# A change to a kernel

A Trainium2 kernel in Tile for eight cores. Each change is traced through the code before it is run; then its result is given, and at the end why.

## The reference

~~~python
import numpy as np
import jax
import jax.numpy as jnp
def _softmax(x, axis=-1):
    return jax.nn.softmax(x, axis=axis)
def _gelu(x):
    return jax.nn.gelu(x, approximate=True)
def _silu(x):
    return jax.nn.silu(x)
def _sigmoid(x):
    return jax.nn.sigmoid(x)
def _layernorm(x, axis=-1, eps=1e-5):
    m = jnp.mean(x, axis=axis, keepdims=True)
    v = jnp.var(x, axis=axis, keepdims=True)
    return (x - m) / jnp.sqrt(v + eps)
def _scatter_add(tgt, idx, src, axis=0):
    return tgt.at[idx].add(src)
def _segment_sum(src, seg, n):
    return jax.ops.segment_sum(src, seg, n)
kernel_name = 'mk_adj_resnorm_d2_adj_64_5a3f1b'
def setup_float32(seed: int = 0):
    np.random.seed(seed)
    _w = jnp.asarray
    def _rec_inputs():
        import jax
        import jax.numpy as jnp
        _gk = jax.random.key(0)
        x = -0.0001071 + 1.001 * jax.random.normal(jax.random.fold_in(_gk, 1), (8, 3000, 64), jnp.float32)
        _a = jax.random.bernoulli(jax.random.fold_in(_gk, 2), 0.00533333, (8, 3000, 3000))
        _af = _a.astype(jnp.float32)
        adj = _af
        return x, adj
    x, adj = _rec_inputs()
    def _L0_gnn_setup():
        import jax, jax.numpy as jnp
        import numpy as np
        B, N, F = (2, 3000, 64)
        H, OUT, ATT = (4, 16, 16)
        DENSITY = 0.01
        key = jax.random.key(0)
        ks = jax.random.split(key, 6)
        h = jax.random.normal(ks[0], (B, N, F), dtype=jnp.float32)
        a = (jax.random.uniform(ks[1], (B, N, N)) < DENSITY).astype(jnp.float32)
        glorot = lambda k, shape: jax.random.uniform(k, shape, jnp.float32, -1.0, 1.0) * jnp.sqrt(6.0 / (shape[-2] + shape[-1]))
        kernel = glorot(ks[2], (H, F, OUT))
        attention_kernel = glorot(ks[3], (H, F, ATT))
        attention_kernel_2 = glorot(ks[4], (H, F, ATT))
        bias = jax.random.normal(ks[5], (1, 1, H, OUT), dtype=jnp.float32) * 0.01
        return {'h': h, 'a': a, 'kernel': kernel, 'attention_kernel': attention_kernel, 'attention_kernel_2': attention_kernel_2, 'bias': bias}
    _L0_gnn_all = _L0_gnn_setup()
    _L0_gnn_in = {k: v for k, v in _L0_gnn_all.items() if k in ('kernel', 'attention_kernel', 'attention_kernel_2', 'bias', )}
    del _L0_gnn_all
    def _L1_gnn_setup():
        import jax, jax.numpy as jnp
        import numpy as np
        B, N, C = (8, 2048, 64)
        N_LAYERS = 3
        def _graph_conv(X, A, Wm, Ws, b):
            M = jnp.einsum('bnc,oc->bno', X, Wm)
            M = jnp.matmul(A, M)
            return M + jnp.einsum('bnc,oc->bno', X, Ws) + b
        key = jax.random.key(0)
        ks = jax.random.split(key, 2 + 3 * N_LAYERS)
        X = jax.random.normal(ks[0], (B, N, C), dtype=jnp.float32)
        A = jax.random.uniform(ks[1], (B, N, N), dtype=jnp.float32)
        inp = {'X': X, 'A': A}
        bound_w = np.sqrt(3.0) * (np.sqrt(2.0 / (1.0 + 5.0)) / np.sqrt(C))
        bound_b = 1.0 / np.sqrt(C)
        for l in range(N_LAYERS):
            inp[f'Wm{l}'] = jax.random.uniform(ks[2 + 3 * l], (C, C), minval=-bound_w, maxval=bound_w, dtype=jnp.float32)
            inp[f'Ws{l}'] = jax.random.uniform(ks[3 + 3 * l], (C, C), minval=-bound_w, maxval=bound_w, dtype=jnp.float32)
            inp[f'b{l}'] = jax.random.uniform(ks[4 + 3 * l], (C,), minval=-bound_b, maxval=bound_b, dtype=jnp.float32)
        return inp
    _L1_gnn_all = _L1_gnn_setup()
    _L1_gnn_in = {k: v for k, v in _L1_gnn_all.items() if k in ('Wm0', 'Ws0', 'b0', 'Wm1', 'Ws1', 'b1', 'Wm2', 'Ws2', 'b2', )}
    del _L1_gnn_all
    return {
        "x": x,
        "adj": adj,
        "L0_gnn_kernel": _L0_gnn_in["kernel"],
        "L0_gnn_attention_kernel": _L0_gnn_in["attention_kernel"],
        "L0_gnn_attention_kernel_2": _L0_gnn_in["attention_kernel_2"],
        "L0_gnn_bias": _L0_gnn_in["bias"],
        "L1_gnn_Wm0": _L1_gnn_in["Wm0"],
        "L1_gnn_Ws0": _L1_gnn_in["Ws0"],
        "L1_gnn_b0": _L1_gnn_in["b0"],
        "L1_gnn_Wm1": _L1_gnn_in["Wm1"],
        "L1_gnn_Ws1": _L1_gnn_in["Ws1"],
        "L1_gnn_b1": _L1_gnn_in["b1"],
        "L1_gnn_Wm2": _L1_gnn_in["Wm2"],
        "L1_gnn_Ws2": _L1_gnn_in["Ws2"],
        "L1_gnn_b2": _L1_gnn_in["b2"],
    }
def reference_float32(x, adj, L0_gnn_kernel, L0_gnn_attention_kernel, L0_gnn_attention_kernel_2, L0_gnn_bias, L1_gnn_Wm0, L1_gnn_Ws0, L1_gnn_b0, L1_gnn_Wm1, L1_gnn_Ws1, L1_gnn_b1, L1_gnn_Wm2, L1_gnn_Ws2, L1_gnn_b2):
    import jax
    import jax.numpy as jnp
    def _L0_gnn_ref(h, a, kernel, attention_kernel, attention_kernel_2, bias):
        import jax, jax.numpy as jnp
        import numpy as np
        B, N, F = (2, 3000, 64)
        H, OUT, ATT = (4, 16, 16)
        DENSITY = 0.01
        feats = jnp.einsum('bnf,hfo->bhno', h, kernel)
        f_self = jnp.einsum('bnf,hfd->hbnd', h, attention_kernel)
        f_other = jnp.einsum('bnf,hfd->hbdn', h, attention_kernel_2)
        a_h = a[None]
        scores = jnp.einsum('hbnd,hbdm->hbnm', f_self, f_other)
        masked = a_h * scores
        masked = jnp.where(masked >= 0, masked, 0.2 * masked)
        masked = masked / jnp.sqrt(jnp.float32(ATT))
        masked = masked + jnp.where(a_h == 0, jnp.float32(-1000000000.0), jnp.float32(0.0))
        attn = jax.nn.softmax(masked, axis=-1)
        attn = attn * jnp.where(a_h == 0, jnp.float32(0.0), jnp.float32(1.0))
        attn = jnp.transpose(attn, (1, 0, 2, 3))
        node_features = jnp.einsum('bhnm,bhmo->bhno', attn, feats)
        node_features = node_features + jnp.transpose(bias, (0, 2, 1, 3))
        node_features = jax.nn.relu(node_features)
        node_features = jnp.transpose(node_features, (0, 2, 1, 3))
        return node_features.reshape(-1, N, H * OUT)
    def _L1_gnn_ref(X, A, Wm0, Ws0, b0, Wm1, Ws1, b1, Wm2, Ws2, b2):
        import jax, jax.numpy as jnp
        import numpy as np
        B, N, C = (8, 2048, 64)
        N_LAYERS = 3
        def _graph_conv(X, A, Wm, Ws, b):
            M = jnp.einsum('bnc,oc->bno', X, Wm)
            M = jnp.matmul(A, M)
            return M + jnp.einsum('bnc,oc->bno', X, Ws) + b
        H = jax.nn.relu(_graph_conv(X, A, Wm0, Ws0, b0))
        H = jax.nn.relu(_graph_conv(H, A, Wm1, Ws1, b1))
        H = _graph_conv(H, A, Wm2, Ws2, b2)
        return H
    x = _layernorm(x + _L0_gnn_ref(x, adj, L0_gnn_kernel, L0_gnn_attention_kernel, L0_gnn_attention_kernel_2, L0_gnn_bias), axis=-1)
    x = _layernorm(x + _L1_gnn_ref(x, adj, L1_gnn_Wm0, L1_gnn_Ws0, L1_gnn_b0, L1_gnn_Wm1, L1_gnn_Ws1, L1_gnn_b1, L1_gnn_Wm2, L1_gnn_Ws2, L1_gnn_b2), axis=-1)
    return x
_drawn_inputs = setup_float32
def setup_float32(seed=0):
    import zlib
    import numpy as np
    out = dict(_drawn_inputs(seed))
    spreads = {}
    factors = {'L0_gnn_bias': 2.809, 'L1_gnn_b1': 7.972, 'L1_gnn_b2': 43.571}
    for name, (base, spread) in spreads.items():
        noise = np.random.default_rng([zlib.crc32(name.encode()), seed]).standard_normal(out[name].shape)
        drawn = base * np.exp(spread * noise) if base else spread * noise
        out[name] = jnp.asarray(drawn.astype(out[name].dtype))
    for name, factor in factors.items():
        out[name] = (out[name] * factor).astype(out[name].dtype)
    return out
def setup_inputs():
    return {k: jnp.asarray(v).astype(jnp.bfloat16) for k, v in setup_float32(0).items()}
def reference(**inputs):
    out = reference_float32(**{k: v.astype(jnp.float32) for k, v in inputs.items()})
    return jax.tree.map(lambda v: v.astype(jnp.bfloat16), out)
~~~

## The kernel

This version passes the check below. Lines that stand in the diff are not repeated here, as marked.

~~~python
import concourse.bass as bass
import concourse.tile as tile
from concourse import mybir
DT = mybir.dt
ALU = mybir.AluOpType
ACT = mybir.ActivationFunctionType
AX = mybir.AxisListType
PSUM = bass.MemoryType.PSUM
N = 3000
F = 64
H = 4
KT = 24
# ... lines 13 to 22 stand in the diff
    return {"x": (b, None, None), "adj": (b, None, None)}
# ... lines 24 to 44 stand in the diff
    x, adj = ins["x"], ins["adj"]
    out = outs[0]
    import contextlib
    es = contextlib.ExitStack()
    with es:
        cst = es.enter_context(tc.tile_pool(name="cst", bufs=1))
        atp = es.enter_context(tc.tile_pool(name="atp", bufs=1))
        AT = []
        for c, (r0, w) in enumerate(CH):
            AT.append(atp.tile([128, KT, w], bf, name=f"at{c}"))
        def load_at(c, pieces):
            r0, w = CH[c]
            for a, b in pieces:
                nc.sync.dma_start_transpose(AT[c][:, a:b, :], adj[0, r0:r0 + w, 128 * a:128 * b])
            nc.sync.dma_start_transpose(AT[c][:, 23:24, :], adj[0, r0:r0 + w, N - 128:N])
        xs = cst.tile([128, KT, F], bf, name="xs")
        nc.scalar.dma_start(xs[:, 0:4, :], x[0, 0:512, :].rearrange("(k p) f -> p k f", p=128))
        watt = cst.tile([64, 3, 4, 16], bf, name="watt")
        for i, nm in enumerate(["L0_gnn_attention_kernel", "L0_gnn_attention_kernel_2", "L0_gnn_kernel"]):
            nc.scalar.dma_start(watt[:, i, :, :], ins[nm].rearrange("h f d -> f h d"))
        nc.scalar.dma_start(xs[:, 4:23, :], x[0, 512:2944, :].rearrange("(k p) f -> p k f", p=128))
        nc.scalar.dma_start(xs[:, 23, :], x[0, N - 128:N, :])
        gb_b = cst.tile([128, 64], bf, name="gb_b")
        nc.scalar.dma_start(gb_b[:], ins["L0_gnn_bias"].rearrange("a b h o -> (a b) (h o)").to_broadcast([128, 64]))
        load_at(0, [(0, 2), (2, 4), (4, 8), (8, 12), (12, 18), (18, 23)])
        wl = cst.tile([64, 6, 64], bf, name="wl")
        for i, nm in enumerate(["Wm0", "Ws0", "Wm1", "Ws1", "Wm2", "Ws2"]):
            nc.sync.dma_start(wl[:, i, :], ins["L1_gnn_" + nm][:, :])
        bl_b = cst.tile([128, 3], bf, name="bl_b")
        for i in range(3):
            for r in range(2):
                nc.sync.dma_start(bl_b[64 * r:64 * r + 64, i:i + 1], ins[f"L1_gnn_b{i}"].rearrange("(c o) -> c o", o=1))
        V = cst.tile([128, KT, H, 32], bf, name="V")
        nc.vector.memset(V[:], 0.0)
        wpad = cst.tile([64, 2, H, 32], bf, name="wpad")
        nc.vector.memset(wpad[:], 0.0)
        ident = cst.tile([128, 128], bf, name="ident")
        nc.gpsimd.memset(ident[:], 0.0)
        nc.gpsimd.affine_select(out=ident[:], in_=ident[:], compare_op=ALU.not_equal, fill=1.0, base=0,
                                pattern=[[-1, 128]], channel_multiplier=1)
        identb = cst.tile([128, 128], bf, name="identb")
        nc.gpsimd.tensor_scalar(identb[:], ident[:], BIG, None, op0=ALU.mult)
# ... lines 87 to 93 stand in the diff
        nc.scalar.activation(warm[:], warm[:], ACT.Exp)
        for i in range(2):
            nc.vector.tensor_copy(wpad[:, i, :, 0:16], watt[:, i, :, :])
        cvec = cst.tile([128, 2], f32, name="cvec")
        nc.vector.reduce_sum(cvec[:, 1:2], ident[:].rearrange("p (h d) -> p d h", h=4)[:, 16, :], axis=AX.X)
# ... lines 99 to 106 stand in the diff
            FSs = {}
            def transposed_x(c):
                r0, w = CH[c]
                pt = psO.tile([128, 512], f32, name="O")
                for k in [k for k in range(KT) if chunk_of(k)[0] == c]:
                    o = chunk_of(k)[1]
                    nc.tensor.matmul(pt[0:64, o:o + 128], xs[:, k, :], ident[:], start=True, stop=True, skip_group_check=True)
                if c == 5:
                    nc.tensor.matmul(pt[0:64, 0:8], xs[:, 19, :], ident[:, 120:128], start=True, stop=True, skip_group_check=True)
                yield 2
                xT = gs.tile([64, 512], bf, name="ln_sq")
                nc.vector.tensor_copy(xT[:, 0:w], pt[0:64, 0:w])
                yield 2
                return xT
            def self_chunk(c, xT=None):
                w = CH[c][1]
                if xT is None:
                    xT = yield from transposed_x(c)
                pg = psO.tile([128, 512], f32, name="O")
                nc.tensor.matmul(pg[:, 0:w], wpad[:, 0, :, :].rearrange("p h d -> p (h d)"), xT[:, 0:w], start=True, stop=True)
# ... lines 127 to 132 stand in the diff
                    eng.tensor_scalar(FSs[c][:, h, 0:w], GS[:, 0:w], hm[:, h:h + 1], None, op0=ALU.mult)
                    yield 2
            def project(c):
                r0, w = CH[c]
                ks = [k for k in range(KT) if chunk_of(k)[0] == c]
                nb = len(ks)
                xT = yield from transposed_x(c)
                pg = psO.tile([128, 512], f32, name="O")
# ... lines 141 to 146 stand in the diff
                    nc.tensor.matmul(pv[:, j, :, :].rearrange("p h d -> p (h d)"), xT[:, o:o + 128],
                                     watt[:, 2, :, :].rearrange("p h d -> p (h d)"), start=True, stop=True, skip_group_check=True)
                yield 2
                for j in range(nb):
                    nc.vector.tensor_copy(V[:, ks[0] + j, :, 0:16], pv[:, j, :, :])
                if c == 5:
                    nc.vector.memset(V[0:64, 23, :, :], 0.0)
                    nc.vector.memset(V[64:DUP, 23, :, :], 0.0)
# ... lines 155 to 205 stand in the diff
                w = CH[c][1]
                if k == 0:
# ... lines 208 to 216 stand in the diff
                ks = [k for k in range(KT) if chunk_of(k)[0] == c]
                nb = len(ks)
                Osb = gs.tile([128, 512], f32, name="Osb")
                nc.vector.tensor_copy(Osb[:, 0:w], Os[c][:, 0:w])
                yield 3
                pO = Os[c][:].rearrange("p (b h o) -> p b h o", b=4, h=4)
                for j, k in enumerate(ks):
# ... lines 224 to 229 stand in the diff
                y = gs.tile([128, 4, F], f32, name="y")
                nc.vector.tensor_tensor(y[:, 0:nb].rearrange("p b (h o) -> p b h o", h=4), pO[:, 0:nb, :, 0:16],
                                        den[:, 0:nb].unsqueeze(3).to_broadcast([128, nb, 4, 16]), op=ALU.mult)
                eng = nc.vector if c == 5 else nc.gpsimd
                yf = y[:, 0:nb].rearrange("p b f -> p (b f)")
                eng.tensor_tensor(y[:, 0:nb], y[:, 0:nb], gb_b[:].unsqueeze(1).to_broadcast([128, nb, F]), op=ALU.add)
                eng.tensor_scalar(yf, yf, 0.0, None, op0=ALU.max)
                eng.tensor_tensor(y[:, 0:nb], y[:, 0:nb], xs[:, ks[0]:ks[0] + nb], op=ALU.add)
# ... lines 238 to 243 stand in the diff
            wait = 0
            def step():
                nonlocal wait
                if wait:
                    wait -= 1
                if work and not wait:
                    try:
                        wait = next(work[0]) or 0
# ... lines 252 to 258 stand in the diff
                        f(i - d)
# ... lines 260 to 267 stand in the diff
                    step()
                if i % 48 % 6 == 2 and i // 48 < 5:
                    c, a = i // 48 + 1, i % 48 // 6 * 3
                    r0, w = CH[c]
                    b = min(a + 3, 23)
                    nc.gpsimd.memset(AT[c][0:1, a:a + 3, 0:1], 0.0)
                    nc.sync.dma_start_transpose(AT[c][:, a:b, :], adj[0, r0:r0 + w, 128 * a:128 * b])
                    if b == 23:
                        nc.sync.dma_start_transpose(AT[c][:, 23:24, :], adj[0, r0:r0 + w, N - 128:N])
                if i % 48 == 20 and i // 48 < 5:
                    work.append(self_chunk(i // 48 + 1))
                j = i - LAG
                if j >= 0 and j % 2:
                    c, k = divmod(j // 2, KT)
# ... lines 282 to 365 stand in the diff
~~~

## The check

Each version is built for the chip and then run in the instruction-level simulator with its race detector on. The run must end, and the outputs must be finite and agree with the reference within bounds. A version can fail by a data race, a semaphore race, a deadlock, NaN or inf, wrong values, a read of memory that it has not written, or a refusal by the build. The simulator fills memory that was never written with NaN and refuses most reads of bytes that still belong to an earlier tile. Tile gives a tile its slot at its first write; tiles of one tag take their slots in the order in which the code first writes them, while other ready work may be reordered; a deadlock over slots is found when the kernel is built.

## Change 1, to the kernel above

~~~diff
--- before.py
+++ after.py
@@ -13,10 +13,10 @@
 BIG = 16256.0
 STARTS = [min(128 * k, N - 128) for k in range(KT)]
 CH = [(0, 512), (512, 512), (1024, 512), (1536, 512), (2048, 512), (2552, 448)]
-KINDS = "XXY"
-OFFSETS = (2, 2, 5, 7)
-EBUFS = {"X": 4, "Y": 3}
-UBUFS = {"X": 2, "Y": 2}
+KINDS = "XXW"
+OFFSETS = (2, 1, 6, 8)
+EBUFS = 5
+LIMIT = 1200.0
 DUP = STARTS[22] + 128 - STARTS[23]
 def input_shard_spec():
     b = ("core_a", "core_b", "hbm")
@@ -24,21 +24,21 @@
 def chunk_of(k):
     c = min(k // 4, 5)
     return c, STARTS[k] - CH[c][0]
-def layernorm(nc, pool, dst, y, nb, eng, mhalf):
-    s = pool.tile([128, 4], DT.float32, name="ln_s")[:, 0:nb]
+def layernorm(nc, pool, dst, y, nb, eng, mhalf, P=128):
+    s = pool.tile([P, 4], DT.float32, name="ln_s")[:, 0:nb]
     nc.vector.reduce_sum(s, y, axis=AX.X)
     nc.vector.tensor_scalar(s, s, 1.0 / F, None, op0=ALU.mult)
     yield
-    eng.tensor_tensor(y, y, s.unsqueeze(2).to_broadcast([128, nb, F]), op=ALU.subtract)
-    sq = pool.tile([128, 4, F], DT.float32, name="ln_sq")[:, 0:nb]
+    eng.tensor_tensor(y, y, s.unsqueeze(2).to_broadcast([P, nb, F]), op=ALU.subtract)
+    sq = pool.tile([P, 4, F], DT.float32, name="ln_sq")[:, 0:nb]
     eng.tensor_tensor(sq, y, y, op=ALU.mult)
     yield
-    v = pool.tile([128, 4], DT.float32, name="ln_v")[:, 0:nb]
+    v = pool.tile([P, 4], DT.float32, name="ln_v")[:, 0:nb]
     nc.vector.reduce_sum(v, sq, axis=AX.X)
     nc.vector.tensor_scalar(v, v, 1.0 / F, 1e-5, op0=ALU.mult, op1=ALU.add)
     yield
-    nc.gpsimd.tensor_tensor(v, v, mhalf[:, 0:nb], op=ALU.pow)
-    eng.tensor_tensor(dst, y, v.unsqueeze(2).to_broadcast([128, nb, F]), op=ALU.mult)
+    nc.gpsimd.tensor_tensor(v, v, mhalf[0:P, 0:nb], op=ALU.pow)
+    eng.tensor_tensor(dst, y, v.unsqueeze(2).to_broadcast([P, nb, F]), op=ALU.mult)
 def kernel(tc, ins, outs):
     nc = tc.nc
     bf, f32, f16 = DT.bfloat16, DT.float32, DT.float16
@@ -87,7 +87,7 @@
         identf = cst.tile([128, 128], f32, name="identf")
         nc.gpsimd.tensor_copy(identf[:], ident[:])
         nc.gpsimd.memset(V[:, :, :, 16:17], 1.0)
-        mhalf = cst.tile([128, 4], f32, name="mhalf")
+        mhalf = cst.tile([128, 8], f32, name="mhalf")
         nc.gpsimd.memset(mhalf[:], -0.5)
         warm = cst.tile([128, 1], f32, name="warm")
         nc.vector.memset(warm[:], 0.0)
@@ -99,8 +99,15 @@
         nc.vector.tensor_scalar(cvec[:, 0:1], cvec[:, 1:2], -BIG, None, op0=ALU.mult)
         hm = cst.tile([128, H], f32, name="hm")
         nc.vector.reduce_sum(hm[:], ident[:].rearrange("p (h d) -> p h d", h=4), axis=AX.X)
-        GO = cst.tile([128, N], bf, name="GO")
+        amax = cst.tile([128, 2, 6], f32, name="amax")
+        fine = cst.tile([128, KT, H], f32, name="fine")
+        flag = cst.tile([1, 1], DT.int32, name="flag")
+        GO = cst.tile([128, 3072], bf, name="GO")
         wlT = cst.tile([128, 6, 64], bf, name="wlT")
+        HT0 = GO[:, 0:1536].rearrange("p (c n) -> p c n", c=3)
+        M0 = GO[:, 1536:3072].rearrange("p (k f) -> p k f", k=KT)
+        bl = cst.tile([128, 3], f32, name="bl")
+        cen = cst.tile([128, 128], f32, name="cen")
         x1 = xs
         with tc.manual_schedule(), tc.tile_pool(name="g", bufs=2) as g, tc.tile_pool(name="gs", bufs=1) as gs, \
              tc.tile_pool(name="psS", bufs=2, space=PSUM) as psS, tc.tile_pool(name="psO", bufs=2, space=PSUM) as psO:
@@ -127,6 +134,7 @@
                 yield 2
                 GS = gs.tile([128, 512], bf, name="ln_sq")
                 nc.vector.tensor_scalar(GS[:, 0:w], pg[:, 0:w], cvec[:, 0:1], None, op0=ALU.add)
+                nc.vector.tensor_reduce(amax[:, 0, c:c + 1], GS[:, 0:w], axis=AX.X, op=ALU.max, apply_absolute_value=True)
                 FSs[c] = g.tile([128, H, 512], bf, name="FS", bufs=2)
                 for h in range(H):
                     eng = nc.vector if c == 0 else nc.gpsimd
@@ -141,6 +149,7 @@
                 nc.tensor.matmul(pg[:, 0:w], wpad[:, 1, :, :].rearrange("p h d -> p (h d)"), xT[:, 0:w], start=True, stop=True)
                 yield 2
                 nc.vector.tensor_scalar(GO[:, r0:r0 + w], pg[:, 0:w], cvec[:, 1:2], None, op0=ALU.add)
+                nc.vector.tensor_reduce(amax[:, 1, c:c + 1], GO[:, r0:r0 + w], axis=AX.X, op=ALU.max, apply_absolute_value=True)
                 pv = psO.tile([128, 4, H, 16], f32, name="O")
                 for j, k in enumerate(ks):
                     o = chunk_of(k)[1]
@@ -155,51 +164,46 @@
                 if c == 0:
                     yield from self_chunk(0, xT)
             tiles = [(c, k, hp) for c in range(6) for k in range(KT) for hp in range(2)]
-            Ss, Us, Es = {}, {}, {}
+            Ss, Es = {}, {}
+            place = {}
+            for a in range(0, len(tiles), 2):
+                place[a], place[a + 1] = (a, 0, False), (a, 1, True)
             def kind(t):
                 return KINDS[t % len(KINDS)]
-            def place(t):
-                if kind(t) == "Y":
-                    return t, 1
-                return t - KINDS[:t % len(KINDS)].count("X") % 2, 2
             def scores(t):
                 c, k, hp = tiles[t]
                 w = CH[c][1]
-                S = Ss[t] = psS.tile([128, 2, 512], f32, name="S" + kind(t), bufs=2 if kind(t) == "X" else 1)
+                S = Ss[t] = psS.tile([128, 2, 512], f32, name="S", bufs=3)
                 for j in range(2):
                     nc.tensor.matmul(S[:, j, 0:w], GO[:, STARTS[k]:STARTS[k] + 128], FSs[c][:, 2 * hp + j, 0:w],
                                      start=True, stop=kind(t) == "X", skip_group_check=True)
-                if kind(t) == "Y":
+                if kind(t) == "W":
                     for j in range(2):
                         nc.tensor.matmul(S[:, j, 0:w], identb[:], AT[c][:, k, :], start=False, stop=True, skip_group_check=True)
             def first(t):
                 c, k, hp = tiles[t]
                 w = CH[c][1]
                 S = Ss.pop(t)
-                t0, n = place(t)
-                if t == t0:
-                    Es[t] = g.tile([128, 2 * n, 512], bf, name="E" + kind(t), bufs=EBUFS[kind(t)])
-                E = Es[t0]
-                hs = slice(2 * (t - t0), 2 * (t - t0) + 2)
+                mask = AT[c][:, k, :].bitcast(DT.int16).unsqueeze(1).to_broadcast([128, 2, w])
+                t0, j, end = place[t]
+                if j == 0:
+                    Es[t] = g.tile([128, 4, 512], bf, name="EG", bufs=EBUFS)
+                T = Es[t0][:, 2 * j:2 * j + 2, 0:w].bitcast(f16)
                 if kind(t) == "X":
-                    T = E[:].bitcast(f16)
-                    nc.vector.tensor_tensor(T[:, hs, 0:w], S[:, :, 0:w], AT[c][:, k, :].bitcast(DT.int16).unsqueeze(1).to_broadcast([128, 2, w]), op=ALU.add)
-                    if t > t0:
-                        U = g.tile([128, 4, 512], f16, name="UX", bufs=UBUFS["X"])
-                        nc.vector.tensor_scalar(U[:, :, 0:w], T[:, :, 0:w], 0.0, 4.0, op0=ALU.max, op1=ALU.mult)
-                        nc.gpsimd.dma_start(out=T[:, :, 0:w], in_=U[:, :, 0:w], accum_op=ALU.add)
+                    nc.vector.tensor_tensor(T, S[:, :, 0:w], mask, op=ALU.add)
                 else:
-                    U = Us[t] = g.tile([128, 2, 512], bf, name="UY", bufs=UBUFS["Y"])
-                    nc.scalar.activation(E[:, :, 0:w], S[:, :, 0:w], ACT.Exp, scale=0.25)
-                    nc.scalar.activation(U[:, :, 0:w], S[:, :, 0:w], ACT.Exp, scale=0.05)
-            def merge(t):
-                if kind(t) == "Y":
-                    w = CH[tiles[t][0]][1]
-                    nc.vector.tensor_tensor(Es[t][:, :, 0:w], Es[t][:, :, 0:w], Us.pop(t)[:, :, 0:w], op=ALU.max)
+                    nc.scalar.activation(T, S[:, :, 0:w], ACT.Copy)
+            def lift(t):
+                w = CH[tiles[t][0]][1]
+                if place[t][2]:
+                    T = Es[place[t][0]][:].bitcast(f16)
+                    U = g.tile([128, 4, 512], f16, name="U", bufs=2)
+                    nc.vector.tensor_scalar(U[:, :, 0:w], T[:, :, 0:w], 0.0, 4.0, op0=ALU.max, op1=ALU.mult)
+                    nc.gpsimd.dma_start(out=T[:, :, 0:w], in_=U[:, :, 0:w], accum_op=ALU.add)
             def weigh(t):
                 w = CH[tiles[t][0]][1]
-                if kind(t) == "X" and place(t)[0] < t:
-                    E = Es[t - 1]
+                if place[t][2]:
+                    E = Es[place[t][0]]
                     nc.scalar.activation(E[:, :, 0:w], E[:, :, 0:w].bitcast(f16), ACT.Exp, scale=0.05)
             Os = {}
             def attend(c, k):
@@ -208,9 +212,8 @@
                     Os[c] = psO.tile([128, 512], f32, name="O")
                 for h in range(H):
                     t = 2 * (c * KT + k) + h // 2
-                    t0 = place(t)[0]
-                    E = Es[t0]
-                    nc.tensor.matmul(Os[c][32 * h:32 * h + 32, 0:w], V[:, k, h, :], E[:, 2 * (t - t0) + h % 2, 0:w],
+                    t0, j, _ = place[t]
+                    nc.tensor.matmul(Os[c][32 * h:32 * h + 32, 0:w], V[:, k, h, :], Es[t0][:, 2 * j + h % 2, 0:w],
                                      start=(k == 0), stop=(k == KT - 1), skip_group_check=True)
             def finish(c):
                 w = CH[c][1]
@@ -224,6 +227,7 @@
                     o = chunk_of(k)[1]
                     nc.tensor.transpose(pO[:, j, :, :].rearrange("p h d -> p (h d)"), Osb[:, o:o + 128], identf[:])
                 yield 1
+                nc.vector.tensor_scalar(fine[:, ks[0]:ks[0] + nb, :], pO[:, 0:nb, :, 16], 1e30, None, op0=ALU.is_le)
                 den = gs.tile([128, 4, 4], f32, name="den")
                 nc.vector.tensor_scalar(den[:, 0:nb], pO[:, 0:nb, :, 16], 1e-30, None, op0=ALU.max)
                 nc.vector.reciprocal(den[:, 0:nb], den[:, 0:nb])
@@ -238,6 +242,47 @@
                 yield 3
                 for _ in layernorm(nc, gs, x1[:, ks[0]:ks[0] + nb], y[:, 0:nb], nb, eng, mhalf):
                     yield 2
+            def prep_weights():
+                nc.vector.tensor_copy(bl[:], bl_b[:])
+                nc.vector.memset(cen[:], 0.0)
+                for r in (slice(0, 64), slice(64, 128)):
+                    nc.vector.tensor_scalar(cen[r, r], identf[r, r], -1.0 / F, None, op0=ALU.add)
+                pw = psS.tile([128, 2, 512], f32, name="S", bufs=3)
+                pv = pw[:].rearrange("p a b -> p (a b)")[:, 0:384].rearrange("p (i f) -> p i f", i=6)
+                for i in range(6):
+                    for r in range(2):
+                        nc.tensor.matmul(pv[64 * r:64 * r + 64, i, :], wl[:, i, :], ident[0:64, 0:64], start=True, stop=True, skip_group_check=True)
+                nc.vector.tensor_copy(wlT[:], pv)
+                yield
+            def prep(c):
+                r0, w = CH[c]
+                ks = [k for k in range(KT) if chunk_of(k)[0] == c]
+                b = 64 * (c % 2)
+                p = psS.tile([128, 2, 512], f32, name="S", bufs=3)
+                if c == 5:
+                    nc.tensor.matmul(p[b:b + 64, 0, 0:8], x1[:, 19, :], ident[:, 120:128], start=True, stop=True, skip_group_check=True)
+                for k in ks:
+                    o = chunk_of(k)[1]
+                    nc.tensor.matmul(p[b:b + 64, 0, o:o + 128], x1[:, k, :], ident[:], start=True, stop=True, skip_group_check=True)
+                nc.vector.tensor_copy(HT0[b:b + 64, c // 2, 0:w], p[b:b + 64, 0, 0:w])
+                yield
+                pm = p[:, 1, 0:256].rearrange("p (j f) -> p j f", j=4)
+                for j, k in enumerate(ks):
+                    o = chunk_of(k)[1]
+                    nc.tensor.matmul(pm[:, j, :], HT0[b:b + 64, c // 2, o:o + 128], wlT[b:b + 64, 0, :], start=True, stop=True, skip_group_check=True)
+                nc.vector.tensor_copy(M0[:, ks[0]:ks[0] + len(ks), :], pm[:, 0:len(ks), :])
+                if c == 5:
+                    nc.vector.memset(M0[0:64, 23, :], 0.0)
+                    nc.vector.memset(M0[64:DUP, 23, :], 0.0)
+            preps = [prep_weights()] + [prep(c) for c in range(6)]
+            def prep_step():
+                if len(preps) == 1 and work:
+                    return
+                for g_ in preps[:2]:
+                    try:
+                        next(g_)
+                    except StopIteration:
+                        preps.remove(g_)
             for _ in project(0):
                 pass
             work = [project(c) for c in range(1, 6)]
@@ -252,7 +297,7 @@
                     except StopIteration:
                         work.pop(0)
             NT = len(tiles)
-            AHEAD, MERGE, WEIGH, LAG = OFFSETS
+            AHEAD, LIFT, WEIGH, LAG = OFFSETS
             for i in range(-AHEAD, NT + LAG):
                 def at(f, d):
                     if 0 <= i - d < NT:
@@ -260,8 +305,8 @@
                 at(scores, -AHEAD)
                 if i < 0:
                     continue
-                at(merge, MERGE)
                 at(first, 0)
+                at(lift, LIFT)
                 at(weigh, WEIGH)
                 step()
                 if i < 40:
@@ -282,84 +327,212 @@
                     attend(c, k)
                     if k == KT - 1:
                         work.append(finish(c))
-            while work:
+                if i >= NT:
+                    prep_step()
+            while work or preps:
                 step()
+                prep_step()
         with tc.tile_pool(name="l", bufs=2) as l, tc.tile_pool(name="psH", bufs=1, space=PSUM) as psH, \
              tc.tile_pool(name="psT", bufs=2, space=PSUM) as psT:
-            bl = l.tile([128, 3], f32, name="bl", bufs=1)
-            nc.vector.tensor_copy(bl[:], bl_b[:])
-            pw = psT.tile([128, 6, 64], f32, name="pt")
-            for i in range(6):
-                for r in range(2):
-                    nc.tensor.matmul(pw[64 * r:64 * r + 64, i, :], wl[:, i, :], ident[0:64, 0:64], start=True, stop=True, skip_group_check=True)
-            nc.vector.tensor_copy(wlT[:], pw[:])
-            def ht_slice(HT, k):
-                c, o = chunk_of(k)
-                b = 64 * (c % 2)
-                return HT[b:b + 64, c // 2, o:o + 128]
-            HT = l.tile([128, 3, 512], bf, name="HT")
-            for c, (r0, w) in enumerate(CH):
-                ks = [k for k in range(KT) if chunk_of(k)[0] == c]
-                b = 64 * (c % 2)
-                pt = psT.tile([128, 512], f32, name="pt")
-                if c == 5:
-                    nc.tensor.matmul(pt[b:b + 64, 0:8], x1[:, 19, :], ident[:, 120:128], start=True, stop=True, skip_group_check=True)
+            def terms(M, ph, pr, ks):
                 for k in ks:
-                    o = chunk_of(k)[1]
-                    nc.tensor.matmul(pt[b:b + 64, o:o + 128], x1[:, k, :], ident[:], start=True, stop=True, skip_group_check=True)
-                nc.vector.tensor_copy(HT[b:b + 64, c // 2, 0:w], pt[b:b + 64, 0:w])
-            for layer in range(3):
-                M = l.tile([128, KT, F], bf, name="M")
-                for c in range(6):
+                    for half in range(2):
+                        c = 2 * pr + half
+                        b = 64 * half
+                        nc.tensor.matmul(ph[b:b + 64, 0:CH[c][1]], M[:, k, :], AT[c][:, k, :], start=(k == 0), stop=False, skip_group_check=True)
+            def own(HT, ph, pr, layer):
+                for half in range(2):
+                    b = 64 * half
+                    w = CH[2 * pr + half][1]
+                    nc.tensor.matmul(ph[b:b + 64, 0:w], wlT[b:b + 64, 2 * layer + 1, :], HT[b:b + 64, pr, 0:w], start=False, stop=True, skip_group_check=True)
+            def activate(HN, ph, pr, layer):
+                for half in range(2):
+                    b = 64 * half
+                    w = CH[2 * pr + half][1]
+                    nc.scalar.activation(HN[b:b + 64, pr, 0:w], ph[b:b + 64, 0:w], ACT.Relu, bias=bl[b:b + 64, layer:layer + 1], scale=1.0)
+            def messages(HT, M, pr, layer):
+                for c in (2 * pr, 2 * pr + 1):
                     ks = [k for k in range(KT) if chunk_of(k)[0] == c]
                     b = 64 * (c % 2)
                     pm = psT.tile([128, 4, F], f32, name="pmm")
                     for j, k in enumerate(ks):
-                        nc.tensor.matmul(pm[:, j, :], ht_slice(HT, k), wlT[b:b + 64, 2 * layer, :], start=True, stop=True, skip_group_check=True)
+                        o = chunk_of(k)[1]
+                        nc.tensor.matmul(pm[:, j, :], HT[b:b + 64, pr, o:o + 128], wlT[b:b + 64, 2 * layer, :], start=True, stop=True, skip_group_check=True)
                     nc.vector.tensor_copy(M[:, ks[0]:ks[0] + len(ks), :], pm[:, 0:len(ks), :])
-                nc.vector.memset(M[0:64, 23, :], 0.0)
-                nc.vector.memset(M[64:DUP, 23, :], 0.0)
-                HN = l.tile([128, 3, 512], bf if layer < 2 else f32, name="HT" if layer < 2 else "HF", bufs=2 if layer < 2 else 1)
+                    if c == 5:
+                        nc.vector.memset(M[0:64, 23, :], 0.0)
+                        nc.vector.memset(M[64:DUP, 23, :], 0.0)
+            def close(ph, pr):
+                HF = l.tile([128, 512], f32, name="HF")
+                if pr == 2:
+                    nc.vector.memset(HF[64:128, 448:512], 0.0)
+                for half in range(2):
+                    b = 64 * half
+                    w = CH[2 * pr + half][1]
+                    nc.vector.scalar_tensor_tensor(HF[b:b + 64, 0:w], ph[b:b + 64, 0:w], bl[b:b + 64, 2:3], HT0[b:b + 64, pr, 0:w],
+                                                   op0=ALU.add, op1=ALU.add)
+                pb = psT.tile([128, 8, F], f32, name="pb", bufs=1)
+                for j in range(4):
+                    nc.tensor.matmul(pb[:].rearrange("p (c j) f -> p j c f", c=2)[:, j], HF[:].rearrange("p (n j) -> p j n", j=4)[:, j, :],
+                                     cen[:], start=True, stop=True, skip_group_check=True)
+                sq = l.tile([128, 8, F], f32, name="sq")
+                nc.scalar.activation(sq[:], pb[:], ACT.Square)
+                v = l.tile([128, 8], f32, name="v")
+                nc.vector.reduce_sum(v[:], sq[:], axis=AX.X)
+                nc.vector.tensor_scalar(v[:], v[:], 1.0 / F, 1e-5, op0=ALU.mult, op1=ALU.add)
+                nc.gpsimd.tensor_tensor(v[:], v[:], mhalf[:], op=ALU.pow)
+                y2 = l.tile([128, 8, F], bf, name="y2")
+                nc.vector.tensor_tensor(y2[:], pb[:], v[:].unsqueeze(2).to_broadcast([128, 8, F]), op=ALU.mult)
+                every = nc.dram_tensor(f"every{pr}", [8, 128, 512], bf)
+                with tc.collective(replica_groups=[list(range(8))], shared_outs=[every[:]], sems=1) as cc:
+                    (recv,) = cc.sems
+                    cc.remote_dma_broadcast_einops(every[:], y2[:].rearrange("p j f -> p (j f)"), remote_sem=recv, repeat="R p f -> S R p f")
+                    cc.wait_inc(recv, 16, acquire=[every[:]])
+                for half in range(2):
+                    c = 2 * pr + half
+                    eng = nc.scalar if pr == 2 and half else nc.sync
+                    p0, p1 = (2, 112) if c == 5 else (0, 128)
+                    r0 = CH[c][0]
+                    eng.dma_start(out[:, r0 + 4 * p0:r0 + 4 * p1, :].rearrange("r (p j) f -> r p (j f)", j=4),
+                                  every[:, p0:p1, 256 * half:256 * half + 256])
+            def guard():
+                m = l.tile([128, 4], f32, name="gm", bufs=1)
+                nc.vector.tensor_reduce(m[:, 0:2], amax[:], axis=AX.X, op=ALU.max)
+                nc.vector.tensor_reduce(m[:, 2:3], fine[:].rearrange("p k h -> p (k h)"), axis=AX.X, op=ALU.min)
+                nc.vector.tensor_scalar(m[:, 2:3], m[:, 2:3], -1e6, 1e6, op0=ALU.mult, op1=ALU.add)
+                nc.vector.tensor_scalar(m[:, 3:4], cvec[:, 1:2], -1.0, 1.0, op0=ALU.mult, op1=ALU.add)
+                nc.vector.tensor_tensor(m[:, 0:1], m[:, 0:1], m[:, 1:2], op=ALU.mult)
+                nc.vector.scalar_tensor_tensor(m[:, 0:1], m[:, 0:1], m[:, 3:4], m[:, 2:3], op0=ALU.mult, op1=ALU.add)
+                pm = psT.tile([128, 4, F], f32, name="pmm")
+                nc.tensor.matmul(pm[0:1, 0, 0:4], m[:, 0:1], hm[:], start=True, stop=True)
+                ok = l.tile([1, 4], f32, name="gok", bufs=1)
+                nc.vector.tensor_scalar(ok[:], pm[0:1, 0, 0:4], LIMIT, None, op0=ALU.is_le)
+                nc.vector.tensor_reduce(ok[:, 0:1], ok[:], axis=AX.X, op=ALU.min)
+                nc.vector.tensor_scalar(flag[:], ok[:, 0:1], -1.0, 1.0, op0=ALU.mult, op1=ALU.add)
+            def attend_exactly():
+                P = 120
+                x1d = nc.dram_tensor("x1d", [N, F], bf)
+                with tc.tile_pool(name="e", bufs=1) as e, tc.tile_pool(name="psE", bufs=1, space=PSUM) as psE:
+                    def split(name, src, shape):
+                        hl = e.tile([shape[0], 2] + shape[1:], bf, name=name)
+                        nc.vector.tensor_copy(hl[:, 0], src)
+                        nc.vector.tensor_tensor(hl[:, 1], src, hl[:, 0], op=ALU.subtract)
+                        return hl
+                    xT = GO[0:64, :]
+                    with tc.For_i(0, N, P) as i:
+                        xr = e.tile([P, F], bf, name="xr")
+                        nc.sync.dma_start(xr[:], x[0, bass.ds(i, P), :])
+                        ps = psE.tile([128, 512], f32, name="fs")
+                        nc.tensor.matmul(ps[0:64, 0:P], xr[:], ident[0:P, 0:P], start=True, stop=True)
+                        nc.vector.tensor_copy(xT[:, bass.ds(i, P)], ps[0:64, 0:P])
+                    wT = e.tile([16, 2, H, 64], bf, name="wT")
+                    for j in range(2):
+                        ps = psE.tile([128, 512], f32, name="fs")
+                        for h in range(H):
+                            nc.tensor.matmul(ps[0:16, 64 * h:64 * h + 64], watt[:, j, h, :], ident[0:64, 0:64], start=True, stop=True, skip_group_check=True)
+                        nc.vector.tensor_copy(wT[:, j, :, :].rearrange("p h f -> p (h f)"), ps[0:16, 0:256])
+                    ps = psE.tile([128, 512], f32, name="fs")
+                    for h in range(H):
+                        nc.tensor.matmul(ps[0:64, 64 * h:64 * h + 64], wT[:, 0, h, :], wT[:, 1, h, :], start=True, stop=True, skip_group_check=True)
+                    G = split("G", ps[0:64, 0:256], [64, 256])
+                    with tc.For_i(0, N, P) as i:
+                        xr = e.tile([P, F], bf, name="xr")
+                        nc.sync.dma_start(xr[:], x[0, bass.ds(i, P), :])
+                        xt = e.tile([64, P], bf, name="xt")
+                        nc.vector.tensor_copy(xt[:], xT[:, bass.ds(i, P)])
+                        y = e.tile([P, 1, F], f32, name="y")
+                        for h in range(H):
+                            a = e.tile([P, N], bf, name="a")
+                            nc.sync.dma_start(a[:], adj[0, bass.ds(i, P), :])
+                            ps = psE.tile([128, 512], f32, name="fs")
+                            for q in range(2):
+                                nc.tensor.matmul(ps[0:64, 0:P], G[:, q, 64 * h:64 * h + 64], xt[:], start=(q == 0), stop=(q == 1))
+                            Q = split("Q", ps[0:64, 0:P], [64, P])
+                            L = e.tile([P, N], f32, name="L")
+                            for m0 in range(0, N, 512):
+                                m1 = min(m0 + 512, N)
+                                ps = psE.tile([128, 512], f32, name="fs")
+                                for q in range(2):
+                                    nc.tensor.matmul(ps[0:P, 0:m1 - m0], Q[:, q, :], xT[:, m0:m1], start=(q == 0), stop=(q == 1))
+                                Lm = L[:, m0:m1]
+                                off = e.tile([P, 512], f32, name="off")[:, 0:m1 - m0]
+                                nc.vector.tensor_tensor(Lm, ps[0:P, 0:m1 - m0], a[:, m0:m1], op=ALU.mult)
+                                nc.vector.scalar_tensor_tensor(Lm, Lm, 0.2, Lm, op0=ALU.mult, op1=ALU.max)
+                                nc.vector.tensor_scalar(off, a[:, m0:m1], 0.0, -1e9, op0=ALU.is_equal, op1=ALU.mult)
+                                nc.vector.scalar_tensor_tensor(Lm, Lm, 0.25, off, op0=ALU.mult, op1=ALU.add)
+                            mx = e.tile([P, 2], f32, name="mx")
+                            nc.vector.tensor_reduce(mx[:, 0:1], L[:], axis=AX.X, op=ALU.max, negate=True)
+                            nc.scalar.activation(L[:], L[:], ACT.Exp, bias=mx[:, 0:1], scale=1.0, accum_out=mx[:, 1:2])
+                            nc.vector.reciprocal(mx[:, 1:2], mx[:, 1:2])
+                            nc.vector.scalar_tensor_tensor(a[:], a[:], 0.0, L[:], op0=ALU.not_equal, op1=ALU.mult)
+                            po = psE.tile([128, 512], f32, name="fo")
+                            for k0 in range(0, KT, 4):
+                                ps = psE.tile([128, 512], f32, name="fs")
+                                for j in range(4):
+                                    s0 = STARTS[k0 + j]
+                                    nc.tensor.matmul(ps[:, 128 * j:128 * j + P], a[:, s0:s0 + 128], ident[0:P, 0:P], start=True, stop=True, skip_group_check=True)
+                                PT = e.tile([128, 4, P], bf, name="PT")
+                                nc.vector.tensor_copy(PT[:], ps[:].rearrange("p (j n) -> p j n", j=4)[:, :, 0:P])
+                                for j in range(4):
+                                    nc.tensor.matmul(po[0:P, 0:16], PT[:, j, :], V[:, k0 + j, h, 0:16], start=(k0 + j == 0), stop=(k0 + j == KT - 1), skip_group_check=True)
+                            nc.vector.tensor_scalar(y[:, 0, 16 * h:16 * h + 16], po[0:P, 0:16], mx[:, 1:2], None, op0=ALU.mult)
+                        y0 = y[:, 0, :]
+                        nc.vector.tensor_tensor(y0, y0, gb_b[0:P, :], op=ALU.add)
+                        nc.vector.tensor_scalar(y0, y0, 0.0, None, op0=ALU.max)
+                        nc.vector.tensor_tensor(y0, y0, xr[:], op=ALU.add)
+                        xn = e.tile([P, 1, F], bf, name="xn")
+                        for _ in layernorm(nc, e, xn[:], y[:], 1, nc.vector, mhalf, P):
+                            pass
+                        nc.sync.dma_start(x1d[bass.ds(i, P), :], xn[:, 0, :])
+                    nc.sync.dma_start(x1[:, 0:23, :], x1d[0:2944, :].rearrange("(k p) f -> p k f", p=128))
+                    nc.sync.dma_start(x1[:, 23, :], x1d[N - 128:N, :])
+                    for c in range(6):
+                        r0, w = CH[c]
+                        ks = [k for k in range(KT) if chunk_of(k)[0] == c]
+                        b = 64 * (c % 2)
+                        ps = psE.tile([128, 512], f32, name="fs")
+                        if c == 5:
+                            nc.tensor.matmul(ps[b:b + 64, 0:8], x1[:, 19, :], ident[:, 120:128], start=True, stop=True, skip_group_check=True)
+                        for k in ks:
+                            o = chunk_of(k)[1]
+                            nc.tensor.matmul(ps[b:b + 64, o:o + 128], x1[:, k, :], ident[:], start=True, stop=True, skip_group_check=True)
+                        nc.vector.tensor_copy(HT0[b:b + 64, c // 2, 0:w], ps[b:b + 64, 0:w])
+            HT, M = HT0, M0
+            for layer in range(3):
+                if layer == 1:
+                    redo = nc.values_load(flag[0:1, 0:1], min_val=0, max_val=1)
+                    with tc.If(redo > 0):
+                        attend_exactly()
+                        for pr in range(3):
+                            messages(HT0, M0, pr, 0)
+                        for pr in range(3):
+                            ph = psH.tile([128, 512], f32, name=f"ph{pr}")
+                            terms(M0, ph, pr, range(KT))
+                            own(HT0, ph, pr, 0)
+                            activate(HT, ph, pr, 0)
+                            messages(HT, M, pr, 1)
+                last = layer == 2
+                if not last:
+                    HN = l.tile([128, 3, 512], bf, name="HN")
+                    MN = l.tile([128, KT, F], bf, name="M")
+                phs = [psH.tile([128, 512], f32, name=f"ph{pr}") for pr in range(3)]
+                if layer == 0:
+                    for pr in range(3):
+                        terms(M, phs[pr], pr, range(20))
                 for pr in range(3):
-                    ph = psH.tile([128, 512], f32, name=f"ph{pr}")
-                    for half in range(2):
-                        c = 2 * pr + half
-                        w = CH[c][1]
-                        b = 64 * half
-                        nc.tensor.matmul(ph[b:b + 64, 0:w], wlT[b:b + 64, 2 * layer + 1, :], HT[b:b + 64, pr, 0:w], start=True, stop=False, skip_group_check=True)
-                    for k in range(KT):
-                        for half in range(2):
-                            c = 2 * pr + half
-                            w = CH[c][1]
-                            b = 64 * half
-                            nc.tensor.matmul(ph[b:b + 64, 0:w], M[:, k, :], AT[c][:, k, :], start=False, stop=(k == KT - 1), skip_group_check=True)
-                    for half in range(2):
-                        c = 2 * pr + half
-                        w = CH[c][1]
-                        b = 64 * half
-                        nc.scalar.activation(HN[b:b + 64, pr, 0:w], ph[b:b + 64, 0:w], ACT.Relu if layer < 2 else ACT.Identity,
-                                             bias=bl[b:b + 64, layer:layer + 1], scale=1.0)
-                HT = HN
-            y2 = l.tile([128, KT, F], bf, name="y2", bufs=1)
-            for c in range(6):
-                ks = [k for k in range(KT) if chunk_of(k)[0] == c]
-                nb = len(ks)
-                b = 64 * (c % 2)
-                pb = psT.tile([128, 4, F], f32, name="pmm")
-                for j, k in enumerate(ks):
-                    nc.tensor.transpose(pb[:, j, :], ht_slice(HT, k), identf[b:b + 64, b:b + 64])
-                y = l.tile([128, 4, F], f32, name="yy")
-                nc.vector.tensor_tensor(y[:, 0:nb], pb[:, 0:nb], x1[:, ks[0]:ks[0] + nb], op=ALU.add)
-                for _ in layernorm(nc, l, y2[:, ks[0]:ks[0] + nb], y[:, 0:nb], nb, nc.vector, mhalf):
-                    pass
-            every = nc.dram_tensor("every", [8, 128, KT * F], bf)
-            with tc.collective(replica_groups=[list(range(8))], shared_outs=[every[:]], sems=1) as cc:
-                (recv,) = cc.sems
-                mine = y2[:].rearrange("p k f -> p (k f)")
-                cc.remote_dma_broadcast_einops(every[:], mine, remote_sem=recv, repeat="R p f -> S R p f")
-                cc.wait_inc(recv, 16, acquire=[every[:]])
-            for r in range(8):
-                eng = [nc.sync, nc.scalar][r % 2]
-                ev = every[r, :, :].rearrange("p (k f) -> p k f", f=F)
-                eng.dma_start(out[r, :2944, :].rearrange("(k p) f -> p k f", p=128), ev[:, 0:23, :])
-                eng.dma_start(out[r, 2944:N, :], ev[DUP:128, 23, :])
+                    if layer == 0:
+                        terms(M, phs[pr], pr, range(20, KT))
+                        if pr == 0:
+                            guard()
+                    else:
+                        terms(M, phs[pr], pr, range(12))
+                        if last and pr:
+                            close(phs[pr - 1], pr - 1)
+                        terms(M, phs[pr], pr, range(12, KT))
+                    own(HT, phs[pr], pr, layer)
+                    if not last:
+                        activate(HN, phs[pr], pr, layer)
+                        messages(HN, MN, pr, layer + 1)
+                if not last:
+                    HT, M = HN, MN
+            close(phs[2], 2)
~~~

### Trace

1. The diff, hunk by hunk.
 - Constants: `KINDS = "XXW"`, `OFFSETS = (2, 1, 6, 8)`, `EBUFS = 5`, `LIMIT`.
 - `layernorm` gains a partition count `P`.
 - `mhalf` widens to 8. `amax`, `fine`, `flag` and `cen` are new, and `bl` moves to `cst`. `GO` becomes [128, 3072], and `HT0` and `M0` are views of it.
 - `self_chunk` and `project` add absolute-max reductions into `amax`.
 - The tile pipeline gets one PSUM tag "S" (3 bufs), tags "EG" and "U", and `lift` in place of `merge`.
 - `finish` writes `fine`.
 - `prep_weights`, `prep` and `prep_step` move the first transposes and messages of the second network into the tail of the attention loop.
 - The last section has a `guard`, a `tc.If` holding `attend_exactly`, and three `close` calls with one collective each.

2. PSUM. In the first section, "S" takes 2 banks x 3 and "O" takes 2, so 8 in all. In the second, `ph0..2` take 3, "pmm" takes 2 and "pb" takes 1 (8 x 64 x 4 = 2048 bytes), making 6. Inside the `If`, "fs" and "fo" bring it to 8. Each fits.

3. SBUF per partition, 32-byte padding.
 - AT: 5 x 24576 + 21504 = 144384. `cst` sums to 20128. Together 164512.
 - First section: g is 8192 + 20480 + 8192 = 36864 and gs about 4.2 KB, near 205600.
 - Second section: l is HF 4096, sq 4096, v 64, y2 2048, gm and gok 64, HN 6144, M 6144 = 22656, giving 187168.
 - Pool e: a 6016, L 12000, off 2048, wT 1024, G 1024, ln_sq 1024, PT 960, Q 480, xt and y 512, xr and xn 256, mx, ln_s and ln_v 96 = 25440.
 - The total is 212608. The Trainium skill's SBUF page gives about 208 KiB usable, which is 212992. It fits, by a few hundred bytes at most.

4. Does the new E path keep its arithmetic? Row 16 of GO is 1 and row 16 of GS is -16256. Kind X adds the int16 view of bf16 1.0, 0x3F80 = 16256; kind W adds `identb` times AT, also 16256. A masked entry stays near -16256, fits f16 and exponentiates to 0. For T > 0, T + 4T scaled by 0.05 is 0.25T. For T < 0 it is 0.05T. These are the leaky values divided by 4.

5. E slots. Pair (0, 1) is written at i = 0 and 1; `lift` of tile 1 runs at i = 2 and `weigh` at i = 7. `attend` of k = 0 comes when j = 1, i = 9. A pair starts every 2 trips, so when the sixth pair is first written at i = 10, the first pair was released by the attend at i = 9. Five slots suffice.

6. Is GO still needed when `HT0` and `M0` overwrite it? The last scores call is issued at i = 285 (tile 287, AHEAD 2). `prep_step` starts at `if i >= NT`, i = 288. Every score matmul precedes the overwrite in code order, and tracked accesses order the write behind them.

7. What does `prep(c)` read? `nc.tensor.matmul(p[b:b + 64, 0, o:o + 128], x1[:, k, :], ident[:], ...)` reads `x1`, and `x1 = xs`. Before `finish(c)` reaches its layernorm, those blocks hold raw x. The question is whether each `prep(c)` is emitted after `finish(c)` has written blocks 4c to 4c+3. Dependencies follow code order, so an early read is a legal read of the old bytes, with no wait.

8. When `finish(c)` enters `work`: `attend` with k = 23 runs at odd j = 48c + 47, so i = 48c + 55.
 - c = 4: i = 247. Its yields are 3, 1, 3 and three of 2, about 13 steps, so it ends near i = 262. `self_chunk(5)`, appended at i = 212, is finished before that. Blocks 0 to 19 are normalized by i = 288, and `work` is then empty.
 - c = 5: j = 287, i = 295. NT + LAG = 296, so this is the last trip of the loop.

9. `prep_step` by hand, with preps = [weights, p0, p1, p2, p3, p4, p5]. Each generator has one yield, so it needs two calls, and `preps[:2]` advances two together.
 - i = 288: weights and p0 yield.
 - i = 289: both stop and are removed.
 - i = 290, 291: p1 and p2.
 - i = 292, 293: p3 and p4. Left: [p5].
 - i = 294: `if len(preps) == 1 and work: return`. The length is 1, but `work` is empty, since `finish(5)` is only appended at i = 295. The guard does not return, and `next(p5)` runs.

10. Could `work` be non-empty at i = 294 after all? The visible appends are `self_chunk` (none after i = 212) and `finish`. Between i = 247 and i = 294 only `finish(4)` is queued, and the loop calls `step()` at least once a trip: 47 calls for about 13 steps. It is empty.

11. The consequence. At i = 294, p5 transposes `x1[:, 19]` (columns 0 to 7, correct) and `x1[:, 20..23]`, which still hold the input x, and copies them into `HT0[64:128, 2, 0:448]`. At i = 295 `finish(5)` is in `work`, so the guard holds p5 until it drains. Then p5's second half builds `M0[:, 20:24]` from the stale HT0; it does not reread `x1`. Nodes 2560 to 2999 therefore enter the second network without attention, bias or first layernorm.

12. Does a later line repair it? `HT0` is rewritten only in `attend_exactly`, under `redo > 0`. `guard` sets flag from score magnitude, `fine` and `cvec`; none looks at HT0. On the ordinary path `own(HT0, ...)` and the residual in `close` use the stale rows. `M0` rows 20 to 23 also feed `terms` for every node.

13. How large is it? The attention adds relu of a weighted mean over about 16 neighbours of features with deviation near 1.26, then normalizes each row. The change to a row is tenths of a unit, added directly as the residual in `close`, far beyond bf16 rounding. The values are finite: xs was fully loaded.

14. The rest, briefly. In `close`, HF columns 448 to 511 of the lower half are zeroed for pr = 2 before the matmul. `cen` is written on both diagonal blocks after its memset. c = 5 stores p from 2 to 111, rows 2560 to 2999, and c = 4 ends at 2560. Each collective has its own DRAM tensor and semaphore, with a wait of 16 before the stores. `bl` and `wlT` are written by `prep_weights` before use. In `guard`, `amax` columns 0 to 5 are all written by the six chunks.

15. Weighing. The narrow SBUF margin and the conditional block carry some build risk, but no printed line breaks there. The early start of `prep(5)` is fixed by loop counts and holds on every schedule: an ordered read of old data, so neither a race nor an unwritten read. The forecast is finite but wrong outputs, worst in the last 440 nodes.

Verdict before the run: it gives wrong values (chance of passing: 7 in 100).

### Result

The version gave wrong values.

~~~text
AssertionError: relative error 2.077967e-02 > 2e-2
assert 0.020779674280782406 < 0.02
~~~

## Trying a fix

Step 11 found it: `next(p5)` at i = 294 precedes `finish(5)`, queued at i = 295, so 440 rows enter `HT0` unnormalized. This explains the finite 2.078e-2 against 2e-2. The repair must hold `prep(5)` until `finish(5)` is queued and drained; the guard in `prep_step` decides that.

~~~diff
--- before.py
+++ after.py
@@ -277,5 +277,5 @@
             preps = [prep_weights()] + [prep(c) for c in range(6)]
             def prep_step():
-                if len(preps) == 1 and work:
+                if len(preps) == 1 and (work or i < NT + LAG - 1):
                     return
                 for g_ in preps[:2]:
~~~

At i = 294 the guard now returns; at i = 295 and in the final loop `work` holds `finish(5)` until its last write to `x1`. Then `prep(5)` runs twice and `preps` empties, so the loop ends. No tile is added, and the earlier preps are unchanged. The remaining risk is a rounding loss elsewhere, since the error stood only slightly above the bound, but the other arithmetic recounts correctly. Chance of passing: 90 in 100.

The patched version passed the check.

The pass confirms that holding `prep(5)` until `finish(5)` is queued and drained removes the failure; the patched version was not run on a chip. It cures the order and gives up only the early start at i = 294, which was the fault. It still rests on a trip count, `NT + LAG - 1`. Under change 1's own guard, a LAG of 7 would queue `finish(5)` at i = 294, before that trip's `prep_step`; that too holds only by count, and it was not run.

## Why change 1 failed

An empty `work` does not mean that every `finish` has been queued, and Tile draws dependencies in emission order, so a read emitted before the write is ordered and no detector objects. Before the change the transposes of `x1` were emitted after `while work:` had drained `finish(5)`. A chip would be harmed too: the emitted order itself reads old data.

The trace in hindsight. The forecast was right. Steps 8 to 11 decided it. Recounted, the 47 step calls, the roughly 13 steps of `finish(4)` and the two-trip removals hold, as do the 212608-byte sum and the 440 nodes. Step 13 sizes the altered rows but never compares them with the check's bound; the result exceeds that bound by only about 4 percent. Step 15's doubt about the build is settled, since the version was built and ran. The message does not show whether the `tc.If` arm was taken, but that arm rebuilds `HT0` and `M0`, so the stated cause needs at least one core that skipped it. The patched version changes nothing but the guard in `prep_step` and passes, which bears the cause out.

To carry over. When work is moved into a software-pipelined tail behind a test that a queue is empty, run the last trips by hand and check that the producer has already been queued when the test is made, not merely that the queue is empty.
